# A change to a kernel

A Trainium2 kernel in Tile for eight cores. Each change is traced through the code before it is run; then its result is given, and at the end why.

## The inputs

From the reference program:

~~~python
kernel_name = 'mk_flamingo_gated_d1_seqx_r4_ed549a'
~~~

The reference program's inputs, by name, type and shape, before any split over the cores:

~~~text
x: bfloat16 [4, 512, 256]
ctx_1024: bfloat16 [4, 512, 256]
g_xattn: bfloat16 [1]
g_ffn: bfloat16 [1]
L0_ffn_gate_w: bfloat16 [16, 256]
L0_ffn_up_w: bfloat16 [16, 1024, 256]
L0_ffn_up_b: bfloat16 [16, 1024]
L0_ffn_gw: bfloat16 [16, 1024, 256]
L0_ffn_gb: bfloat16 [16, 1024]
L0_ffn_down_w: bfloat16 [16, 256, 1024]
L0_ffn_down_b: bfloat16 [16, 256]
L0_ffn_sh_gate_w: bfloat16 [512, 256]
L0_ffn_sh_up_w: bfloat16 [512, 256]
L0_ffn_sh_down_w: bfloat16 [256, 512]
~~~

## The kernel

This version passes the check below. Parts that the changes do not touch are left out, as marked.

~~~python
import numpy as np
import ml_dtypes
from contextlib import ExitStack
import concourse.bass as bass
import concourse.tile as tile
from concourse import mybir
F32 = mybir.dt.float32
BF = mybir.dt.bfloat16
I32 = mybir.dt.int32
F16 = mybir.dt.float16
Alu = mybir.AluOpType
Act = mybir.ActivationFunctionType
BIG = 1.0e30
W = 16
SH = (24, 18, 12, 6, 0)
HP = 20
NT = 287
HR = 144
RS = 34
DS = 33
CM = 64
CH = [(0, 32), (32, 96), (96, 160), (160, 224), (224, 288)]
def input_shard_spec():
    b = ("core_a", "core_b")
    e = ("core_a", "core_b", "hbm")
    s = {"x": (b, None, None), "ctx_1024": (b, None, None)}
    for n in ("up_w", "gw", "down_w"):
        s["L0_ffn_" + n] = (e, None, None)
    for n in ("up_b", "gb", "down_b"):
        s["L0_ffn_" + n] = (e, None)
    return s
def apx(t, off, dims, p0=0, np_=None):
    a = t[:]
    ps = a.ap[0][0]
    n = a.ap[0][1] if np_ is None else np_
    return bass.AP(a.tensor, a.offset + p0 * ps + off, [[ps, n]] + dims)
def kernel(tc, ins, outs):
    nc = tc.nc
    with ExitStack() as es:
        body(tc, nc, ins, outs, es)
def body(tc, nc, ins, outs, es):
    def pool(name, bufs=1, **k):
        return es.enter_context(tc.tile_pool(name=name, bufs=bufs, **k))
    PS = bass.MemoryType.PSUM
    cst = pool("cst")
    wtp = pool("wtp")
    dram = pool("dram", space=bass.MemoryType.DRAM)
    V, S, G, T, SP = nc.vector, nc.scalar, nc.gpsimd, nc.tensor, nc.sync
    x, ctx = ins["x"], ins["ctx_1024"]
    big_cm = tc.tile_pool(name="big", bufs=1)
    pre_cm = tc.tile_pool(name="pre", bufs=1)
    big, pre = big_cm.__enter__(), pre_cm.__enter__()
    Ct = cst.tile([128, 4, 256], BF, name="Ct")
    Xt = pre.tile([128, 4, 256], BF, name="Xt")
    identb = cst.tile([128, 128], BF, name="identb")
    gb = cst.tile([128, 2], BF, name="gxb")
    tg = cst.tile([128, 2], F32, name="tg")
    eps = cst.tile([128, 1], F32, name="eps")
    junk = cst.tile([128, 1], F32, name="junk")
    onef = pre.tile([128, 128], F32, name="onef")
    oneh = pre.tile([128, 512], BF, name="oneh")
    R = big.tile([64, NT + 1, RS], F32, name="R")
    mm = big.tile([128, 17, 2, HR], F16, name="mm")
    P = big.tile([128, 18, 1 + HR], F16, name="P")
    E = big.tile([64, 32], I32, name="E")
    M = [big.tile([64, DS], F32, name="M%d" % i) for i in range(2)]
    Db = [pre.tile([64, CM, DS], F32, name="Db%d" % i) for i in range(3)]
    padt = pre.tile([64, 512], F32, name="padt")
    DD = dram.tile([2, 288 + 64, 512], F32, name="DD")
    dd = DD[:]
    s6 = pre.tile([128, 4, 6], F32, name="s6")
    m2 = pre.tile([128, 4, 2], F32, name="m2")
    psum_ = pre.tile([128, 4, 128], F32, name="psum_")
    sqj = pre.tile([128, 256], BF, name="sqj")
    sqs = pre.tile([128, 4], F32, name="sqs")
    qn = pre.tile([128, 2, 4, 3], F32, name="qn")
    ve = pre.tile([128, 4], F32, name="ve")
    rv = pre.tile([128, 4], F32, name="rv")
    sb = pre.tile([128, 4], F32, name="sb")
    pc = pre.tile([128, 2, 3, 4, 3], BF, name="pc")
    er = pre.tile([128, 2, 2, 4, 3], F32, name="er")
    aug = pre.tile([128, 2, 4, 3, 6], BF, name="aug")
    dg = pre.tile([128, 4, 128], F32, name="dg")
    xT = pre.tile([128, 2, 512], BF, name="xT")
    cT = pre.tile([128, 2, 512], BF, name="cT")
    cTr = pre.tile([128, 2, 512], BF, name="cTr")
    xA = pre.tile([18, 512], BF, name="xA")
    cA = pre.tile([18, 512], BF, name="cA")
    cAr = pre.tile([18, 512], BF, name="cAr")
    sB = pre.tile([128, 512], F32, name="sB")
    sB0 = pre.tile([64, 512], F32, name="sB0")
    rows = [pre.tile([128, 512], F32, name="rows%d" % i) for i in range(2)]
    Draw = [pre.tile([64, CM, W], F32, name="Draw%d" % i) for i in range(3)]
    idf = pre.tile([128, 128], F32, name="idf")
    mtp_cm = tc.tile_pool(name="mtp", bufs=1)
    mtp = mtp_cm.__enter__()
    psd_cm = tc.tile_pool(name="psd", bufs=2, space=PS)
    pst_cm = tc.tile_pool(name="pst", bufs=1, space=PS)
    psd, pst = psd_cm.__enter__(), pst_cm.__enter__()
    def mms(p, ck, d, ks):
        r0, r1 = CH[ck]
        n = r1 - r0
        h = 32 if ck == 0 else 64
        for k in ks:
            np_ = 128 if k < 2 else 18
            base = k * 512 if k < 2 else 0
            tA = ((cT, cTr)[d] if k < 2 else (cA, cAr)[d])
            tB = xT if k < 2 else xA
            r = apx(tB, base + (511 if d else 0), [[-1 if d else 1, 512]], 0, np_)
            T.matmul(out=p[h * d:h * d + n], lhsT=apx(tA, base + r0, [[1, n]], 0, np_), rhs=r, start=(k == 0), stop=(k == 2))
    def dout(ck, d, eng):
        r0, r1 = CH[ck]
        n = r1 - r0
        h = 32 if ck == 0 else 64
        dst = bass.AP(dd.tensor, dd.offset + (d * 352 + r0) * 512, [[512, n], [2 * 512 + W, 32], [1, W]])
        eng.dma_start(out=dst, in_=rows[ck % 2][h * d:h * d + n, :].rearrange("p (l j) -> p l j", j=W))
    def din(ck, d, eng):
        r0, r1 = CH[ck]
        n = r1 - r0
        src = bass.AP(dd.tensor, dd.offset + (d * 352 + r0) * 512, [[W, 32], [512, n], [1, W]])
        eng.dma_start(out=Draw[ck % 3][32 * d:32 * d + 32, 0:n, :], in_=src)
    def dcalc(ck):
        p = psd.tile([128, 512], F32, name="pd")
        for d in range(2):
            mms(p, ck, d, range(3))
        o = rows[ck % 2]
        S.activation(out=o[:], in_=p[:], func=Act.Relu, scale=-1.0)
        G.tensor_tensor(out=o[:], in0=o[:], in1=sB[:], op=Alu.mult)
    def dchunk(ck, calc=True):
        if calc:
            dcalc(ck)
        for f in (dout, din):
            for d in range(2):
                f(ck, d, SP)
    def dsqrt(ck):
        r0, r1 = CH[ck]
        n = r1 - r0
        dr, db = Draw[ck % 3], Db[ck % 3]
        for q in range(2):
            S.activation(out=apx(db, q * (DS + 1) + 1, [[2 * DS, n // 2], [2, W]]), in_=apx(dr, q * W, [[2 * W, n // 2], [1, W]]),
                         func=Act.Sqrt)
    def put(E, i, k, n, p, rep):
        o = apx(aug, i * 72 + k, [[6, 12], [1, n]])
        s_ = apx(pc, (i * 3 + p) * 12, [[1, 12], [0 if rep else 12, n]])
        E.tensor_copy(out=o, in_=s_)
    ET = mybir.EngineType
    man = ExitStack()
    man.enter_context(tc.manual_schedule(engines={ET.PE, ET.Activation, ET.SP, ET.DVE}))
    manp = ExitStack()
    manp.enter_context(tc.manual_schedule(engines={ET.Pool}))
    if True:
        SP.dma_start(out=Xt[:], in_=x[0].rearrange("(c p) d -> p c d", p=128))
        S.dma_start(out=identb[:], in_=nc.inline_tensor(np.eye(128).astype(ml_dtypes.bfloat16), name="identb")[:, :])
        S.dma_start(out=Ct[:], in_=ctx[0].rearrange("(c p) d -> p c d", p=128))
        V.memset(eps[:], 1e-5)
        V.memset(oneh[:], 1.0)
        V.memset(onef[:], 1.0)
        S.activation(out=junk[:], in_=eps[:], func=Act.Sqrt)
        G.memset(padt[:], BIG)
        G.memset(R[:, 1:, 0:1], BIG)
# ... lines 161 to 164 left out
        for i, n in enumerate(("g_xattn", "g_ffn")):
            g = ins[n]
            SP.dma_start(out=gb[:, i:i + 1], in_=bass.AP(g[:].tensor, g[:].offset, [[0, 128], [1, 1]]))
        pw = pst.tile([128, 512], F32, name="pw")
        def warm(n):
            for _ in range(n):
                T.matmul(out=pw[:], lhsT=oneh[:, 0:128], rhs=oneh[:], start=True, stop=True)
        ptr = {}
        def transp(i, src):
            for k in range(2):
                ptr[i, k] = p = pst.tile([128, 512], BF, name="ptr%d%d" % (i, k))
                for c in range(4):
                    T.transpose(p[:, c * 128:(c + 1) * 128], src[:, c, k * 128:(k + 1) * 128], identb[:])
# ... lines 178 to 183 left out
        V.tensor_scalar(out=ve[:], in0=m2[:, :, 1], scalar1=1e-5, scalar2=None, op0=Alu.add)
        G.memset(qn[:, 1, :, 2], 1.0)
        for c in range(4):
            if c < 2:
                G.tensor_tensor(out=psum_[:, 2 * c:2 * c + 2, :], in0=Ct[:, 2 * c:2 * c + 2, 0:128], in1=Ct[:, 2 * c:2 * c + 2, 128:256], op=Alu.add)
        S.copy(out=xT[:, 0, :], in_=ptr[0, 0][:])
        S.activation(out=sqj[:], in_=Ct[:, 0, :], func=Act.Square, accum_out=sqs[:, 0:1])
        S.activation(out=qn[:, 0, :, 1], in_=m2[:, :, 1], func=Act.Sqrt, bias=eps[:])
        for c in range(1, 4):
            S.activation(out=sqj[:], in_=Ct[:, c, :], func=Act.Square, accum_out=sqs[:, c:c + 1])
        V.tensor_scalar(out=qn[:, 0, :, 0], in0=m2[:, :, 0], scalar1=-1.0, scalar2=None, op0=Alu.mult)
        V.reciprocal(out=rv[:], in_=ve[:])
        V.tensor_copy(out=xT[:, 1, :], in_=ptr[0, 1][:])
        warm(2)
        transp(1, Ct)
        V.tensor_scalar(out=qn[:, 0, :, 1], in0=qn[:, 0, :, 1], scalar1=-0.5, scalar2=None, op0=Alu.mult)
        V.scalar_tensor_tensor(out=rv[:], in0=rv[:], scalar=256.0, in1=m2[:, :, 1], op0=Alu.mult, op1=Alu.mult)
        V.reciprocal(out=sb[:], in_=qn[:, 0, :, 1])
        V.tensor_tensor(out=qn[:, 0, :, 2], in0=qn[:, 0, :, 1], in1=rv[:], op=Alu.mult)
        V.tensor_reduce(out=qn[:, 1, :, 0], in_=psum_[:], axis=mybir.AxisListType.X, op=Alu.add)
        V.tensor_copy(out=pc[:, 0, 0], in_=qn[:, 0])
        G.tensor_tensor(out=dg[:], in0=apx(idf, 0, [[0, 4], [1, 128]]), in1=apx(sb, 0, [[1, 4], [0, 128]]), op=Alu.mult)
        V.tensor_copy(out=qn[:, 1, :, 1], in_=sqs[:])
        V.tensor_tensor(out=er[:, 0, 0], in0=qn[:, 0], in1=pc[:, 0, 0], op=Alu.subtract)
        V.tensor_copy(out=pc[:, 1, 0], in_=qn[:, 1])
        V.tensor_copy(out=pc[:, 0, 1], in_=er[:, 0, 0])
        V.tensor_tensor(out=er[:, 1, 0], in0=qn[:, 1], in1=pc[:, 1, 0], op=Alu.subtract)
        V.tensor_tensor(out=er[:, 0, 1], in0=er[:, 0, 0], in1=pc[:, 0, 1], op=Alu.subtract)
        V.tensor_copy(out=pc[:, 1, 1], in_=er[:, 1, 0])
        V.tensor_copy(out=pc[:, 0, 2], in_=er[:, 0, 1])
        V.tensor_tensor(out=er[:, 1, 1], in0=er[:, 1, 0], in1=pc[:, 1, 1], op=Alu.subtract)
        put(V, 1, 5, 1, 0, False)
        put(V, 1, 3, 2, 0, False)
        V.tensor_copy(out=pc[:, 1, 2], in_=er[:, 1, 1])
# ... lines 218 to 223 left out
        p0 = [psd.tile([128, 512], F32, name="pd") for d in range(2)]
        warm(2)
        mms(p0[0], 0, 0, (0,))
        psb = pst.tile([128, 512], F32, name="psb")
        T.matmul(out=psb[:], lhsT=onef[:], rhs=dg[:].rearrange("p c n -> p (c n)"), start=True, stop=True)
        S.copy(out=sB0[0:32], in_=psb[0:32])
        S.copy(out=sB0[32:64], in_=apx(psb, 511, [[-1, 512]], 32, 32))
        pa = [pst.tile([128, 512], BF, name="ptr0%d" % i)[0:18] for i in range(2)]
# ... lines 232 to 234 left out
        V.tensor_copy(out=xA[:], in_=pa[0])
        V.tensor_copy(out=cA[:], in_=pa[1])
        V.tensor_copy(out=apx(cAr, 511, [[-1, 512]]), in_=pa[1])
        mms(p0[0], 0, 0, (1,))
        mms(p0[1], 0, 1, (0, 1))
        for d in range(2):
            mms(p0[d], 0, d, (2,))
            V.scalar_tensor_tensor(out=rows[0][32 * d:32 * d + 32], in0=p0[d][32 * d:32 * d + 32], scalar=0.0, in1=sB0[32 * d:32 * d + 32],
                                   op0=Alu.min, op1=Alu.mult)
            dout(0, d, (SP, S)[d])
        S.mul(out=sB[0:64], in_=psb[0:64], mul=-1.0)
        S.mul(out=sB[64:128], in_=apx(psb, 511, [[-1, 512]], 64, 64), mul=-1.0)
# ... lines 247 to 263 left out
        G.memset(Db[2][32:33, :, 0:1], BIG)
        G.memset(mm[64:128, :, :, NT - HR:HR], 0.0)
        dsqrt(1)
        dchunk(2)
    pst_cm.__exit__(None, None, None)
    raw_cm = tc.tile_pool(name="raw", bufs=2)
    psw_cm = tc.tile_pool(name="psw", bufs=2, space=PS)
    raw, psw = raw_cm.__enter__(), psw_cm.__enter__()
    wts, wload = weights(nc, ins, wtp, raw, psw, identb)
    Dkr = {t: Db[ck % 3][:, t - r0, :] for ck, (r0, r1) in enumerate(CH) for t in range(r0, r1)}
    shm = [0] + list(range(31))
    rvm = [31 - i for i in range(32)]
    def scan_y(t):
        V.tensor_tensor_scan(out=R[:, t + 1, 1:34], data0=M[(t // 2) % 2][:], data1=Dkr[t], initial=BIG, op0=Alu.min, op1=Alu.add)
    def scan_z(t):
        V.tensor_tensor_scan(out=R[:, t + 1, 1:34], data0=R[:, t, 0:33], data1=Dkr[t], initial=BIG, op0=Alu.min, op1=Alu.add)
    def pairmin(t):
        V.tensor_tensor(out=apx(M[(t // 2) % 2], 1, [[2, W]]), in0=apx(R, t * RS + 1, [[2, W]]),
                        in1=apx(R, t * RS + 3, [[2, W]]), op=Alu.min)
    def choices(t0, t1):
        n = t1 - t0
        up = apx(R, t0 * RS + 3, [[2, 16], [RS, n]])
        dg = apx(R, t0 * RS + 1, [[2, 16], [RS, n]])
        lf = apx(R, (t0 + 1) * RS + 1, [[2, 16], [RS, n]])
        g = t0 // HR
        mL, mD = (mm[64 * g:64 * g + 64, g:g + 16, k, t0 - HR * g:t1 - HR * g] for k in range(2))
        if t1 == NT:
            tm = [mtp.tile([64, 16, n], F32, name="cmin%d" % i) for i in range(2)]
            V.tensor_tensor(out=tm[0][:], in0=dg, in1=up, op=Alu.min)
            V.tensor_tensor(out=tm[1][:], in0=lf, in1=up, op=Alu.min)
            V.tensor_tensor(out=mL, in0=lf, in1=tm[0][:], op=Alu.is_lt)
            V.tensor_tensor(out=mD, in0=dg, in1=tm[1][:], op=Alu.is_le)
        else:
            f = [mtp.tile([64, 16, 48], F32, name="cf%d" % i, bufs=1) for i in range(3)]
            h = [mtp.tile([64, 16, 48], F16, name="ch%d" % i, bufs=2) for i in range(3)]
            f = [v[:, :, 0:n] for v in f]
            h = [v[:, :, 0:n] for v in h]
            G.tensor_tensor(out=f[1], in0=dg, in1=lf, op=Alu.subtract)
            G.tensor_tensor(out=f[2], in0=up, in1=lf, op=Alu.subtract)
            G.tensor_tensor(out=f[0], in0=dg, in1=up, op=Alu.subtract)
            for i in (1, 2, 0):
                S.activation(out=h[i], in_=f[i], func=Act.Sign)
                S.activation(out=h[i], in_=h[i], func=Act.Relu)
            G.tensor_tensor(out=mL, in0=h[1], in1=h[2], op=Alu.mult)
            G.tensor_tensor(out=h[0], in0=h[0], in1=h[1], op=Alu.add)
            S.activation(out=mD, in_=h[0], func=Act.Relu, scale=-1.0, bias=1.0)
    ends = [48, 96, 144, 192, 232, 254, 270, NT]
    K = None
    pairmin(0)
    scan_y(0)
    t0 = 0
    for t in range(0, NT - 1, 2):
        scan_z(t + 1)
        V.stream_shuffle(out=M[(t // 2 + 1) % 2][:, 0:1], in_=R[:, t + 1, 33:34], mask=shm)
        pairmin(t + 2)
        if t + 3 < NT:
            V.stream_shuffle(out=R[:, t + 3, 0:1], in_=R[:, t + 2, 33:34], mask=shm)
        scan_y(t + 2)
        if t + 2 in (36, 72):
# ... lines 323 to 327 left out
        if t + 2 == 40:
            K = consts(nc, cst, ins, tg)
        if t + 2 == CH[0][1]:
            dsqrt(2)
        if t + 2 in range(54, 190, 12):
            next(wload, None)
        if t + 2 == 150:
            for g in range(2):
                S.copy(out=P[64 * g:64 * g + 64, g, :], in_=K["row"][64 * g:64 * g + 64, :])
            G.memset(P[0:64, 1:18, 0:1], 0.0)
            G.memset(E[:], 0)
        if t + 2 == 232:
            S.activation(out=tg[:], in_=gb[:], func=Act.Tanh)
            S.activation(out=junk[:], in_=eps[:], func=Act.Sqrt)
        if t + 2 in ends:
            choices(t0, t + 2)
            t0 = t + 2
    choices(ends[-2], NT)
    x1 = cst.tile([128, 2, 256], F32, name="x1")
    for cm in (psw_cm, raw_cm, psd_cm, mtp_cm, pre_cm):
        cm.__exit__(None, None, None)
    with ExitStack() as es2:
        def pool2(name, bufs=1, **k):
            return es2.enter_context(tc.tile_pool(name=name, bufs=bufs, **k))
        backtrack(tc, nc, ins, pool2, K, R, mm, Ct, x1, shm, rvm, P, E)
    big_cm.__exit__(None, None, None)
    moe(tc, nc, ins, outs, pool, K, x1, wts, identb, man, manp)
def const(nc, pool, name, arr, dtype=F32, eng=None):
    arr = np.ascontiguousarray(arr)
    t = pool.tile(list(arr.shape), dtype, name=name)
    (eng or nc.gpsimd).dma_start(out=t[:], in_=nc.inline_tensor(arr, name="k_" + name)[tuple(slice(None) for _ in arr.shape)])
    return t
def consts(nc, bt, ins, tg):
    N = NT
    SP, S, G = nc.sync, nc.scalar, nc.gpsimd
    f = np.float32
    K = {}
    def c(name, arr, dtype=F32):
        K[name] = const(nc, bt, name, arr, dtype, SP)
# ... lines 367 to 373 left out
    c("key", np.broadcast_to(key, (64, N + 1)).astype(np.float16), F16)
    kk = 2.0 * np.arange(1, 2 * HR + 1).reshape(2, 1, 1, HR) - np.array([0.0, 1.0]).reshape(1, 1, 2, 1)
    c("key2", np.broadcast_to(kk, (2, 64, 2, HR)).reshape(128, 2, HR).astype(np.float16), F16)
    rw = np.arange(-2, HR - 1)[None, :] + np.repeat([0, HR], 64)[:, None]
    c("row", rw.astype(np.float16), F16)
    so = np.zeros((64, 3), f)
# ... lines 380 to 391 left out
    K["hmask"] = bt.tile([32, 256], F16, name="hmask")
    SP.dma_start(out=K["hmask"][:], in_=hmd[bass.ds(half, 1), :, :].rearrange("o p q -> (o p) q"))
    K["Xo"] = bt.tile([128, 2, 256], BF, name="Xo")
    SP.dma_start(out=K["Xo"][:], in_=ins["x"][0, bass.ds(half * 256, 256), :].rearrange("(c p) d -> p c d", p=128))
    K["tg"] = tg
    identf = const(nc, bt, "identf", np.eye(128, dtype=f), eng=SP)
# ... lines 398 to 404 left out
    K["selA"] = bt.tile([80, 130], BF, name="selA")
# ... lines 406 to 413 left out
    for i in range(6):
        z = 0x4B000000 if i >= 3 else 0
        s_ = SH[i] if i < 5 else 0
        t_, n_ = k_ << s_, np.where(k_ > 0, (k_ << s_) - 1, 0) | 0x80000000
        tb[:, i] = np.stack([z ^ t_, z ^ n_] + [np.full(128, z)] * 3, 1)
# ... lines 419 to 424 left out
    inf = np.zeros((128, 2, 16, 5)); inf[..., 0] = np.arange(128)[:, None, None]; inf[..., 1] = np.arange(16)
    c("info", inf.astype(NB), BF)
    K["identf"] = identf
    K["ones"] = bt.tile([32, 128], F16, name="ones")
    nc.vector.memset(K["ones"][:], 1.0)
    K["junk"] = bt.tile([128, 1], F32, name="junk2")
    K["eps"] = bt.tile([128, 1], F32, name="eps2")
    nc.gpsimd.memset(K["eps"][:], 1e-5)
    K["st"] = bt.tile([128, 2, 6], F32, name="st2")
    K["mv"] = bt.tile([128, 2, 2], F32, name="mv2")
    K["rs"] = bt.tile([128, 2], F32, name="rs2")
    return K
def backtrack(tc, nc, ins, pool, K, R, mm, Ct, x1, shm, rvm, P, E):
    PS = bass.MemoryType.PSUM
    V, S, G, T, SP = nc.vector, nc.scalar, nc.gpsimd, nc.tensor, nc.sync
    bt = pool("bt")
    N = NT
    prio, cw1, cw2, so, codes, ic, hmask, Xo, ones = (K[k] for k in ("prio", "cw1", "cw2", "so", "codes", "ic", "hmask", "Xo", "ones"))
    gx = K["tg"][:, 0:1]
    X = mybir.AxisListType.X
    qq = [bt.tile([128, 2, HR], F16, name="qq%d" % i) for i in range(2)]
    Gt = bt.tile([64, 1 + N], I32, name="Gt")
    hl = bt.tile([64, 2], F32, name="hl")
    br = bt.tile([32, 18], F32, name="br")
    C = bt.tile([32, 36], F32, name="C")
    sq = [bt.tile([32, 32], F32, name="sq%d" % i) for i in range(2)]
    sqt = [bt.tile([32, 32], F32, name="sqt%d" % i) for i in range(2)]
    gm = bt.tile([32, 1], F32, name="gm")
    Wt = bt.tile([32, 36], F32, name="Wt")
    oh = bt.tile([32, 36], F32, name="oh")
    wm = bt.tile([32, 1], F32, name="wm")
    inj = bt.tile([64, 16], F32, name="inj")
    ib = bt.tile([32, 16], F32, name="ib")
    jk = bt.tile([32, 36], F32, name="jk")
    xc = bt.tile([32, 2], F32, name="xc")
    xs = bt.tile([32, 1], F32, name="xs")
    se = bt.tile([128, 3, 16], F32, name="se")
    sx = bt.tile([128, 1], F32, name="sx")
    cu = bt.tile([64, 16, 2, N], F16, name="cu")
    Mx = bt.tile([64, 16, 1 + N], F16, name="Mx")
    Dl = bt.tile([64, 16, 1 + N], F16, name="Dl")
    Ef = bt.tile([64, 32], I32, name="Ef")
    cur = bt.tile([64, 17], F32, name="cur")
    meet = []
    def m(fn, *a, **k):
        meet.append(lambda: fn(*a, **k))
    def allred(i, src, dst, op):
        m(V.tensor_reduce, out=sq[i][:, 0:1], in_=src, axis=X, op=op)
        m(V.transpose, out=sqt[i][:], in_=sq[i][:])
        m(V.tensor_reduce, out=sq[i][0:1, 1:2], in_=sqt[i][0:1, :], axis=X, op=op)
        m(V.stream_shuffle, out=dst, in_=sq[i][:, 1:2], mask=[0] * 32)
    rb = apx(br, 15, [[-1, 16]])
    m(V.stream_shuffle, out=br[:, 0:16], in_=apx(R, N * RS + 3, [[2, 16]], 32, 32), mask=rvm)
    m(V.stream_shuffle, out=br[:, 16:18], in_=apx(R, (N - 1) * RS + 33, [[-RS, 2]], 32, 32), mask=rvm)
    m(V.stream_shuffle, out=hl[:], in_=R[:, N - 1:N + 1, 33], mask=shm)
    m(V.memset, hl[0:1, :], BIG)
    m(V.tensor_tensor, out=C[:, 0:16], in0=apx(R, N * RS + 3, [[2, 16]], 0, 32), in1=rb, op=Alu.add)
    m(V.tensor_tensor, out=C[:, 16:32], in0=apx(R, N * RS + 1, [[2, 16]], 0, 32), in1=rb, op=Alu.add)
    m(V.tensor_tensor, out=C[:, 32:34], in0=hl[0:32, :], in1=br[:, 15:17], op=Alu.add)
    m(V.tensor_tensor, out=C[:, 34:36], in0=hl[0:32, :], in1=br[:, 16:18], op=Alu.add)
    m(V.memset, sq[0][:], BIG)
    m(V.memset, sq[1][:], 0.0)
    allred(0, C[:], gm[:], Alu.min)
    m(V.scalar_tensor_tensor, out=Wt[:], in0=C[:], scalar=gm[:], in1=prio[:], op0=Alu.is_equal, op1=Alu.mult)
    allred(1, Wt[:], wm[:], Alu.max)
    m(V.tensor_scalar, out=oh[:], in0=Wt[:], scalar1=wm[:], scalar2=None, op0=Alu.is_equal)
    m(V.tensor_scalar, out=inj[0:32, :], in0=oh[:, 0:16], scalar1=574.0, scalar2=None, op0=Alu.mult)
    m(V.scalar_tensor_tensor, out=jk[:], in0=oh[:], scalar=1.0, in1=cw1[:], op0=Alu.mult, op1=Alu.mult, accum_out=xc[:, 0:1])
    m(V.scalar_tensor_tensor, out=jk[:], in0=oh[:], scalar=1.0, in1=cw2[:], op0=Alu.mult, op1=Alu.mult, accum_out=xc[:, 1:2])
    m(V.tensor_tensor, out=ib[:], in0=apx(oh, 15, [[-1, 16]]), in1=apx(oh, 31, [[-1, 16]]), op=Alu.add)
    m(V.scalar_tensor_tensor, out=inj[0:32, 0:15], in0=oh[:, 17:32], scalar=574.0, in1=inj[0:32, 0:15], op0=Alu.mult, op1=Alu.add)
    m(V.stream_shuffle, out=xs[:], in_=xc[:, 0:1], mask=list(range(1, 32)) + [0])
    m(V.tensor_scalar, out=ib[:], in0=ib[:], scalar1=574.0, scalar2=None, op0=Alu.mult)
    m(V.tensor_tensor, out=ib[:, 15:16], in0=ib[:, 15:16], in1=xc[:, 1:2], op=Alu.add)
    m(V.tensor_tensor, out=inj[0:32, 15:16], in0=inj[0:32, 15:16], in1=xs[:], op=Alu.add)
    m(V.stream_shuffle, out=inj[32:64, :], in_=ib[:], mask=rvm)
    m(V.tensor_tensor, out=se[64:128], in0=apx(inj, 0, [[0, 3], [1, 16]]), in1=codes[:], op=Alu.is_equal)
    m(V.tensor_copy, out=Dl[:, 1:16, N], in_=inj[:, 0:15])
    m(V.memset, Dl[:, 0, N:N + 1], 0.0)
    LH = bt.tile([64, 2, 16], F32, name="LH")
    LB = bt.tile([32, 2, 16], F32, name="LB")
    idl = bt.tile([64, 16], F32, name="idl")
    LP = bt.tile([32, 2, 16], F16, name="LP")
    rh = bt.tile([32, 2, 16, 16], F16, name="rh")
    for j in range(12, -1, -4):
        for g in range(2):
            n = N - HR if g else HR
            G.tensor_tensor(out=cu[:, j:j + 4, :, HR * g:HR * g + n], in0=mm[64 * g:64 * g + 64, j + g:j + g + 4, :, 0:n],
                            in1=apx(K["key2"], 0, [[0, 4], [HR, 2], [1, n]], 64 * g, 64), op=Alu.mult)
    G.memset(Mx[:, :, 0:1], 0.0)
    for j in range(17):
        p0, p1 = (64 if j == 16 else 0), (64 if j == 0 else 128)
        q = qq[j % 2]
        def one():
            if meet:
                meet.pop(0)()
        one()
        V.tensor_tensor(out=q[p0:p1], in0=mm[p0:p1, j], in1=apx(P, j * (1 + HR) + 1, [[-1, 2], [1, HR]], p0, p1 - p0), op=Alu.mult)
        if j:
            V.tensor_copy(out=P[64:128, j + 1, 0:1], in_=P[0:64, j, HR:HR + 1])
        one()
        if j == 16:
            V.tensor_copy(out=Gt[:, 1:1 + HR], in_=P[0:64, 16, 1:1 + HR])
        V.tensor_tensor_scan(out=P[p0:p1, j + 1, 1:1 + HR], data0=q[p0:p1, 0, :], data1=q[p0:p1, 1, :], initial=P[p0:p1, j + 1, 0:1], op0=Alu.max, op1=Alu.max)
    V.scalar_tensor_tensor(out=se[64:128], in0=se[64:128], scalar=1.0, in1=apx(P, 2 * (1 + HR) + N - HR - 2, [[1, 3], [1 + HR, 16]], 64, 64), op0=Alu.mult, op1=Alu.mult, accum_out=sx[64:128])
    V.tensor_copy(out=Gt[:, 1 + HR:1 + N], in_=P[64:128, 17, 1:1 + N - HR])
    V.tensor_copy(out=Gt[:, 0:1], in_=sx[64:128])
    for f_ in meet:
        f_()
    for ds_, eng, last, keep in (((0,), SP, 1, HP), ((1,), S, 1, HP), ((0, 1), T, HP + 1, 32)):
        e = [0, 0]
        for s in range(31, last - 1, -1):
            for d in ds_:
                q = 32 * d + s
                v = nc.values_load(Gt[q:q + 1, bass.ds(e[d], 1)], engines=[eng.engine], min_val=0, max_val=N,
                                   skip_runtime_bounds_check_because="the table holds rows 0..N by construction")
                if s <= keep:
                    eng.store(E[32 * d:32 * d + 1, s - 1:s], v)
                e[d] = v
    for j in range(15, -1, -1):
        V.tensor_tensor_scan(out=Mx[:, j, 1:1 + N], data0=cu[:, j, 0, :], data1=cu[:, j, 1, :], initial=0.0, op0=Alu.max, op1=Alu.max)
        (G if j > 2 else V).tensor_tensor(out=Dl[:, j, 0:N], in0=Mx[:, j, 1:1 + N], in1=Mx[:, j, 0:N], op=Alu.subtract)
    V.tensor_copy(out=idl[0:1, 0:1], in_=Dl[0:1, 3, 0:1])
    V.transpose(out=Ef[:], in_=E[:])
    V.scalar_tensor_tensor(out=cur[:, 16:17], in0=Ef[:, 0:1], scalar=2.0, in1=inj[:, 15:16], op0=Alu.mult, op1=Alu.add)
    psm = pool("psm", space=PS)
    dum = psm.tile([128, 384], F32, name="dum")
    def warm(n, t_=None):
        for i in range(n):
            if i == 0 and t_ is not None:
                T.matmul(out=dum[:, 0:288], lhsT=K["row"][0:64, 0:128], rhs=t_[:], start=True, stop=True)
            T.matmul(out=dum[:], lhsT=K["oneb"][:], rhs=K["blkb"][:, 0].rearrange("p a b -> p (a b)"), start=True, stop=True)
    for j in range(15, -1, -1):
        jk2 = bt.tile([64, 1 + N], F16, name="jk2" if j not in (15, 4) else "jk%d" % j)
# ... lines 559 to 562 left out
        jk3 = jk2
        V.scalar_tensor_tensor(out=jk2[:], in0=K["key"][:], scalar=cur[:, j + 1:j + 2], in1=Dl[:, j, :], op0=Alu.is_le, op1=Alu.mult, accum_out=cur[:, j:j + 1])
    V.tensor_scalar(out=idl[:], in0=cur[:, 1:17], scalar1=0.5, scalar2=so[:, 2:3], op0=Alu.is_lt, op1=Alu.mult)
    V.tensor_scalar(out=LH[:], in0=apx(cur, 0, [[1, 2], [1, 16]]), scalar1=so[:, 0:1], scalar2=so[:, 1:2], op0=Alu.mult, op1=Alu.add)
    V.tensor_tensor(out=LH[:, 0, :], in0=LH[:, 0, :], in1=idl[:], op=Alu.add)
    V.stream_shuffle(out=LB[:], in_=apx(LH, 15, [[16, 2], [-1, 16]], 32, 32), mask=rvm)
    V.tensor_tensor(out=LP[:, 0, :], in0=LH[0:32, 0, :], in1=LB[:, 1, :], op=Alu.min)
    V.tensor_tensor(out=LP[:, 1, :], in0=LH[0:32, 1, :], in1=LB[:, 0, :], op=Alu.max)
    V.tensor_tensor(out=rh[:], in0=apx(LP, 0, [[16, 2], [0, 16], [1, 16]]), in1=apx(hmask, 0, [[0, 2], [1, 256]]), op=Alu.mult)
    pb = psm.tile([128, 2, 256], F32, name="pb")
    T.matmul(out=pb[:], lhsT=ones[:], rhs=rh[:].rearrange("p a q j -> p (a q j)"), start=True, stop=True)
    warm(4)
    lim = bt.tile([128, 2, 256], F16, name="lim")
    S.copy(out=lim[:, 0, :], in_=pb[:, 0, :])
    S.copy(out=lim[:, 1, :], in_=pb[:, 1, :])
    ge = bt.tile([128, 4, 2, 256], BF, name="ge")
    p = [psm.tile([128, 256], F32, name="pe%d" % k) for k in range(2)]
    def lo_(c):
        V.tensor_scalar(out=ge[:, c, 0, :], in0=lim[:, 0, :], scalar1=ic[:, c:c + 1], scalar2=None, op0=Alu.is_le)
    for c in range(4):
        if c == 0:
            lo_(0)
            lo_(1)
        elif c > 1:
            lo_(c)
        V.tensor_scalar(out=ge[:, c, 1, :], in0=lim[:, 1, :], scalar1=ic[:, c:c + 1], scalar2=-1.0, op0=Alu.is_lt, op1=Alu.mult)
        for a_ in range(2):
            for k in range(2):
                T.matmul(out=p[k][:], lhsT=ge[:, c, a_, 128 * k:128 * k + 128], rhs=Ct[:, c, :], start=(c == 0 and a_ == 0), stop=(c == 3 and a_ == 1))
    warm(11)
    st, mv, rs = K["st"], K["mv"], K["rs"]
    def x1_(k):
        V.scalar_tensor_tensor(out=x1[:, k, :], in0=p[k][:], scalar=gx, in1=Xo[:, k, :], op0=Alu.mult, op1=Alu.add)
    def bn_(k):
        V.bn_stats(out=st[:, k, :], in_=x1[:, k, :])
    def ag_(k):
        V.bn_aggr(out=mv[:, k, :], in_=st[:, k, :])
    def ve_(k):
        S.activation(out=rs[:, k:k + 1], in_=mv[:, k, 1:2], func=Act.Sqrt, bias=K["eps"][:])
    for f_, k in ((x1_, 0), (x1_, 1), (bn_, 0), (bn_, 1), (ag_, 0), (ag_, 1), (ve_, 0), (ve_, 1)):
        f_(k)
    S.activation(out=K["junk"][:], in_=K["eps"][:], func=Act.Sigmoid)
    for k in range(2):
        V.reciprocal(out=rs[:, k:k + 1], in_=rs[:, k:k + 1])
NB = ml_dtypes.bfloat16
def weights(nc, ins, wtp, raw, psw, identb):
    S, T, Q = nc.scalar, nc.tensor, nc.sync
    w = {}
    w["up"] = wtp.tile([128, 2, 2, 1024], BF, name="upT")
    w["g"] = wtp.tile([128, 2, 2, 1024], BF, name="gT")
    w["dn"] = wtp.tile([128, 2, 8, 256], BF, name="dnT")
    w["sg"] = wtp.tile([128, 2, 512], BF, name="sgT")
    w["su"] = wtp.tile([128, 2, 512], BF, name="suT")
    w["sd"] = wtp.tile([128, 4, 256], BF, name="sdT")
    w["gate"] = wtp.tile([128, 2, 80], F32, name="gateT")
    w["b"] = wtp.tile([128, 2, 2, 8], F32, name="biasf")
    w["db"] = wtp.tile([128, 2, 256], BF, name="dnb")
    bb = wtp.tile([128, 2, 2, 8], BF, name="biasb")
    def load():
        def tr(dst, src, n):
            p = psw.tile([128, 1024], BF, name="pw")
            for i, b in enumerate(src):
                T.transpose(p[:, 128 * i:128 * i + 128], b, identb[:])
            S.copy(out=dst, in_=p[:, 0:128 * n])
        def rawt():
            return raw.tile([128, 2, 8, 256], BF, name="raw")
        ru, rg = rawt(), rawt()
        Q.dma_start(out=ru[:], in_=ins["L0_ffn_up_w"][:, :, :].rearrange("e (c p) d -> p e c d", p=128))
        Q.dma_start(out=rg[:], in_=ins["L0_ffn_gw"][:, :, :].rearrange("e (c p) d -> p e c d", p=128))
        with nc.allow_non_contiguous_dma("per-feature biases"):
            Q.dma_start(out=bb[:, 0], in_=ins["L0_ffn_up_b"][:, :].rearrange("e (c p) -> p e c", p=128))
            Q.dma_start(out=bb[:, 1], in_=ins["L0_ffn_gb"][:, :].rearrange("e (c p) -> p e c", p=128))
        db = ins["L0_ffn_down_b"][:, :]
        Q.dma_start(out=w["db"][:], in_=bass.AP(db.tensor, db.offset, [[0, 128], [256, 2], [1, 256]]))
        rga = raw.tile([16, 256], BF, name="rga", bufs=1)
        Q.dma_start(out=rga[:], in_=ins["L0_ffn_gate_w"][:, :])
        yield
        for key, r in (("up", ru), ("g", rg)):
            for e in range(2):
                for k in range(2):
                    tr(w[key][:, e, k, :], [r[:, e, c, 128 * k:128 * k + 128] for c in range(8)], 8)
                if e == 0:
                    yield
            if key == "up":
                rd = rawt()[:].rearrange("p e (k c) f -> p e k (c f)", k=2)
                Q.dma_start(out=rd, in_=ins["L0_ffn_down_w"][:, :, :].rearrange("e (k p) f -> p e k f", p=128))
            else:
                rsh = rawt()[:].rearrange("p e (a c) f -> p (e a) c f", a=2)
                for i, name in enumerate(("L0_ffn_sh_gate_w", "L0_ffn_sh_up_w")):
                    Q.dma_start(out=rsh[:, i], in_=ins[name][:, :].rearrange("(c p) d -> p c d", p=128))
                rsd = rsh[:, 2].rearrange("p (k c) f -> p k (c f)", k=2)
                Q.dma_start(out=rsd, in_=ins["L0_ffn_sh_down_w"][:, :].rearrange("(k p) f -> p k f", p=128))
            yield
        for e in range(2):
# ... lines 657 to 664 left out
        p = psw.tile([128, 1024], BF, name="pw")
# ... lines 666 to 670 left out
        S.copy(out=w["b"][:], in_=bb[:])
    return w, load()
def moe(tc, nc, ins, outs, pool, K, x1, w, identb, man, manp):
    from concourse.kernels.custom_comms.mesh import tile_mesh_allgather_device, tile_mesh_alltoall_device
    PS = bass.MemoryType.PSUM
    V, S, G, T, SP = nc.vector, nc.scalar, nc.gpsimd, nc.tensor, nc.sync
    grp = [list(range(8))]
    mo = pool("mo")
    identf, selA, blkb, tabs, c23, trib, oneb, io256, io2k, info = (K[k] for k in ("identf", "selA", "blkb", "tabs", "c23", "trib", "oneb", "io256", "io2k", "info"))
    gf = K["tg"][:, 1:2]
    mv, rs = K["mv"], K["rs"]
    hf = mo.tile([128, 2, 256], F32, name="hf")
    hb = mo.tile([128, 2, 256], BF, name="hb")
    for c in range(2):
        V.tensor_scalar(out=hf[:, c, :], in0=x1[:, c, :], scalar1=mv[:, c, 0:1], scalar2=rs[:, c:c + 1], op0=Alu.subtract, op1=Alu.mult)
    hall = mo.tile([128, 16, 256], BF, name="hall")
    sall = mo.tile([80, 8, 256], BF, name="sall")
    hT = mo.tile([128, 2, 256], F32, name="hT")
    hTb = mo.tile([128, 2, 256], BF, name="hTb")
    so = mo.tile([80, 256], F32, name="so")
    s1 = mo.tile([80, 256], F32, name="s1")
    F = mo.tile([80, 256], BF, name="F")
    psh_cm = tc.tile_pool(name="psh", bufs=1, space=PS)
    psh = psh_cm.__enter__()
    if True:
        p = [psh.tile([128, 256], F32, name="pht%d" % k) for k in range(2)]
# ... lines 697 to 699 left out
        V.tensor_copy(out=hT[:, 0], in_=p[0][:])
        S.copy(out=hT[:, 1], in_=p[1][:])
        for k in range(2):
            V.tensor_copy(out=hTb[:, k], in_=hT[:, k])
        V.tensor_copy(out=hb[:], in_=hf[:])
        q = psh.tile([80, 256], F32, name="plg")
        for k in range(2):
            T.matmul(out=q[:], lhsT=w["gate"][:, k, :], rhs=hT[:, k, :], start=(k == 0), stop=(k == 1))
        S.activation(out=so[:], in_=q[:], func=Act.Sigmoid)
        top = [t_[:].bitcast(BF).rearrange("p (f two) -> p f two", two=2)[:, :, 1] for t_ in (so, s1)]
        V.tensor_tensor(out=s1[:], in0=so[:], in1=top[0], op=Alu.subtract)
        S.copy(out=F[0:32], in_=top[0][0:32])
        V.tensor_tensor(out=F[64:80], in0=s1[64:80], in1=top[1][64:80], op=Alu.subtract)
        S.copy(out=F[32:64], in_=top[1][32:64])
# ... lines 714 to 717 left out
    th = mo.tile([128, 5], I32, name="th")
    nx = mo.tile([128, 5], I32, name="nx")
    cD = mo.tile([128, 1], F32, name="cD")
    cA = mo.tile([128, 1], F32, name="cA")
    ind = mo.tile([128, 3], BF, name="ind")
    o5 = mo.tile([1, 3], BF, name="o5")
    jkA = mo.tile([128, 1024], BF, name="jkA")
    scT = mo.tile([128, 2, 16], F32, name="scT")
    sel = mo.tile([128, 2, 16], BF, name="sel")
    ex = mo.tile([128, 2, 16], BF, name="ex")
    slot = mo.tile([128, 2, 16], F32, name="slot")
    zz = mo.tile([128, 16], F32, name="zz")
    rsd = mo.tile([128, 2, 16], F32, name="rsd")
    shh = mo.tile([128, 4, 256], BF, name="shh")
    su = mo.tile([128, 4, 256], BF, name="su")
    sg = mo.tile([128, 4, 256], BF, name="sg")
    ga = [mo.tile([128, 2, 256], F32, name="ga%d" % i) for i in range(2)]
    G.memset(o5[:], 1.0)
    V.tensor_copy(out=th[:], in_=tabs[:, 0])
# ... lines 737 to 739 left out
    ptB_cm = tc.tile_pool(name="ptB", bufs=1, space=PS)
    ptB = ptB_cm.__enter__()
    pB = [ptB.tile([128, 1024], F32, name="pB%d" % i) for i in range(2)]
    def fill(n, dum):
        for _ in range(n):
            T.matmul(out=dum, lhsT=oneb[:], rhs=blkb[:, 0].rearrange("p a b -> p (a b)"), start=True, stop=True)
    with tc.tile_pool(name="pss", bufs=2, space=PS) as pss:
        for c2 in range(2):
            pg = pss.tile([128, 2, 256], F32, name="psg")
            pu = pss.tile([128, 2, 256], F32, name="psu")
# ... lines 750 to 754 left out
            a = ga[c2]
            S.activation(out=a[:], in_=pg[:], func=Act.Sigmoid)
            S.copy(out=su[:, 2 * c2:2 * c2 + 2, :], in_=pu[:])
            V.tensor_tensor(out=sg[:, 2 * c2:2 * c2 + 2, :], in0=pg[:], in1=a[:], op=Alu.mult)
        fill(5, pB[1][:, 0:384])
    sv = sall[:].rearrange("p r t -> p (r t)")
    with tc.tile_pool(name="pst2", bufs=1, space=PS) as pt:
        for c in (0, 2, 1, 3):
            T.matmul(out=pB[c // 2][:, 512 * (c % 2):512 * (c % 2) + 512], lhsT=selA[:, 0:128], rhs=sv[:, 512 * c:512 * c + 512], start=True, stop=True)
        ptk = pt.tile([128, 16, 2], F32, name="ptk")
        for c in range(16):
            T.matmul(out=ptk[:, c, :], lhsT=sv[:, 128 * c:128 * c + 128], rhs=selA[:, 128:130], start=True, stop=True)
        dum = pt.tile([128, 384], F32, name="dum")
        fill(5, dum[:])
        pos = {}
        def upd(i):
            V.scalar_tensor_tensor(out=th[:, 3:5], in0=pos[i][:].bitcast(I32), scalar=SH[i] if i < 2 else 0, in1=nx[:, 3:5], op0=Alu.logical_shift_left, op1=Alu.bitwise_xor)
        for i in range(5):
            jkD = mo.tile([128, 1024], BF, name="jkD", bufs=2)
            V.tensor_scalar(out=jkD[:], in0=pB[0][:], scalar1=th[:, 0:1].bitcast(F32), scalar2=256.0, op0=Alu.is_ge, op1=Alu.add, accum_out=cD[:])
            S.activation(out=jkA[:], in_=pB[1][:], func=Act.Sign, bias=th[:, 1:2].bitcast(F32), accum_out=cA[:])
            if i:
                upd(i - 1)
            V.tensor_tensor(out=nx[:, 3:5], in0=th[:, 3:5], in1=tabs[:, i + 1, 3:5], op=Alu.bitwise_xor)
            if i < 4:
                V.tensor_tensor(out=nx[:, 0:3], in0=apx(th, 2, [[0, 3]]), in1=tabs[:, i + 1, 0:3], op=Alu.bitwise_xor)
            V.scalar_tensor_tensor(out=ind[:], in0=apx(cA, 0, [[0, 3]]), scalar=-0.5, in1=apx(cD, 0, [[0, 3]]), op0=Alu.mult, op1=Alu.is_le)
            if i == 0:
                V.tensor_copy(out=scT[:], in_=ptk[:].rearrange("p c e -> p e c"))
# ... lines 784 to 789 left out
            if i == 3:
                V.tensor_copy(out=info[:, :, :, 4], in_=rsd[:])
            wv = max(0, i - 1) % 3 if i in (2, 3) else 0
            pn = pt.tile([128, 3], F32, name="pn")
            po = pt.tile([128, 2], F32, name="po")
# ... lines 795 to 801 left out
            fill(7, dum[:])
            sh = SH[i] if i < 2 else 0
            if i < 4:
                V.scalar_tensor_tensor(out=th[:, 0:3], in0=pn[:].bitcast(I32), scalar=sh, in1=nx[:, 0:3], op0=Alu.logical_shift_left, op1=Alu.bitwise_xor)
            pos[i] = po
        upd(4)
        V.tensor_tensor(out=sel[:], in0=scT[:], in1=apx(th, 3, [[1, 2], [0, 16]]).bitcast(F32), op=Alu.is_ge)
        for e in range(2):
            V.tensor_tensor_scan(out=ex[:, e, 1:16], data0=sel[:, e, 0:15], data1=zz[:, 0:15], initial=0.0, op0=Alu.add, op1=Alu.add)
        psl = pt.tile([128, 2, 16], F32, name="ptk")
        T.matmul(out=psl[:], lhsT=trib[:], rhs=sel[:], start=True, stop=False)
        T.matmul(out=psl[:], lhsT=oneb[:], rhs=ex[:], start=False, stop=True)
        V.tensor_copy(out=slot[:], in_=psl[:])
        S.activation(out=cA[:], in_=cD[:], func=Act.Silu)
    ptB_cm.__exit__(None, None, None)
    Sm = mo.tile([128, 16, 2, 256], BF, name="Sm")
    xg = mo.tile([128, 2, 512], BF, name="xg")
    tk = mo.tile([128, 4, 5], F32, name="tk")
    tid = mo.tile([128, 4], F32, name="tid")
    scs = mo.tile([128, 4], F32, name="scs")
    ST = mo.tile([128, 4, 2048], BF, name="ST")
    hc = mo.tile([128, 2, 8, 256], BF, name="hc")
    eo = mo.tile([128, 4, 256], BF, name="eo")
    dbs = mo.tile([128, 4, 256], F32, name="dbs")
    gb = [mo.tile([128, 256], F32, name="gb%d" % i) for i in range(2)]
    pg2_cm, psf_cm = tc.tile_pool(name="psg2", bufs=1, space=PS), tc.tile_pool(name="psf", bufs=2, space=PS)
    pg2, psf = pg2_cm.__enter__(), psf_cm.__enter__()
    if True:
        pk = [pg2.tile([128, 512], F32, name="pxg%d" % k) for k in range(2)]
# ... lines 831 to 835 left out
        V.tensor_tensor(out=shh[:], in0=sg[:], in1=su[:], op=Alu.mult)
        for e in range(2):
            for k in range(2):
                (S.copy if k == 0 else V.tensor_copy)(out=xg[:, k, 256 * e:256 * e + 256], in_=pk[k][:, 256 * e:256 * e + 256])
        man.close()
        def upgate(e):
            for c in range(8):
                pg = psf.tile([128, 256], F32, name="pfg")
                pu = psf.tile([128, 256], F32, name="pfu")
                for k in range(2):
                    T.matmul(out=pg[:], lhsT=w["g"][:, e, k, 128 * c:128 * c + 128], rhs=xg[:, k, 256 * e:256 * e + 256], start=(k == 0), stop=(k == 1))
                for k in range(2):
                    T.matmul(out=pu[:], lhsT=w["up"][:, e, k, 128 * c:128 * c + 128], rhs=xg[:, k, 256 * e:256 * e + 256], start=(k == 0), stop=(k == 1))
                a = gb[c % 2]
                S.activation(out=a[:], in_=pg[:], func=Act.Silu, bias=w["b"][:, 1, e, c:c + 1])
                V.scalar_tensor_tensor(out=hc[:, e, c, :], in0=pu[:], scalar=w["b"][:, 0, e, c:c + 1], in1=a[:], op0=Alu.add, op1=Alu.mult)
        def down(e):
            for hh in range(2):
                po = psf.tile([128, 256], F32, name="pfo")
                for c in range(8):
                    T.matmul(out=po[:], lhsT=hc[:, e, c, 128 * hh:128 * hh + 128], rhs=w["dn"][:, e, c, :], start=(c == 0), stop=(c == 7))
                gq = 2 * e + hh
                V.scalar_tensor_tensor(out=eo[:, gq, :], in0=po[:], scalar=scs[:, gq:gq + 1], in1=dbs[:, gq, :], op0=Alu.mult, op1=Alu.add)
        upgate(0)
        p = pg2.tile([128, 4, 128], F32, name="pxg0")
# ... lines 861 to 864 left out
        V.tensor_copy(out=tk[:], in_=p[:, :, 0:5])
        V.scalar_tensor_tensor(out=tid[:], in0=tk[:, :, 1], scalar=128.0, in1=tk[:, :, 0], op0=Alu.mult, op1=Alu.add)
        V.tensor_tensor(out=scs[:], in0=tk[:, :, 4], in1=tk[:, :, 3], op=Alu.add)
        V.tensor_tensor(out=scs[:], in0=scs[:], in1=tk[:, :, 2], op=Alu.add)
        for gq in range(4):
            S.activation(out=dbs[:, gq, :], in_=w["db"][:, gq // 2, :], func=Act.Copy, scale=scs[:, gq:gq + 1])
        upgate(1)
        for gq in range(4):
# ... lines 873 to 876 left out
    part = [mo.tile([128, 8, b - a], BF, name="part%d" % i) for i, (c, a, b) in enumerate(pcs)]
    rcv = [mo.tile([128, 8, b - a], BF, name="rcv%d" % i) for i, (c, a, b) in enumerate(pcs)]
    fin = [mo.tile([128, 8, 256], BF, name="fin%d" % c) for c in range(2)]
    fo = [mo.tile([128, b - a], BF, name="fo%d" % i) for i, (c, a, b) in enumerate(pcs)]
    of = outs[0][:, :, :].flatten().rearrange("(r c p d) -> c p r d", r=8, c=2, p=128)
    with tc.manual_schedule(engines={mybir.EngineType.PE}):
        pz = []
        for i, (c, a, b) in enumerate(pcs):
            pz.append((pg2, pg2, psf)[i].tile([128, b - a], F32, name=("pxg0", "pxg1", "pfo")[i]))
# ... lines 886 to 888 left out
        for i, (c, a, b) in enumerate(pcs):
            m = 512 // (b - a)
            for r in range(0, 8, m):
                p = psf.tile([128, m, b - a], F32, name=("pfg", "pfu")[n_ev % 2])
                for u in range(m):
                    for gq in range(4):
                        T.matmul(out=p[:, u, :], lhsT=ST[:, gq, 256 * (r + u) + 128 * c:256 * (r + u) + 128 * c + 128], rhs=eo[:, gq, a:b], start=(gq == 0), stop=(gq == 3))
                (S.copy if n_ev % 2 == 0 else V.tensor_copy)(out=part[i][:, r:r + m, :], in_=p[:])
                n_ev += 1
            tile_mesh_alltoall_device(tc, rcv[i][:], part[i][:], replica_groups=grp, stream=i)
# ... lines 899 to 909 left out
~~~

## The check

Each version is built for the chip and then run in the instruction-level simulator with its race detector on. The run must end, and the outputs must be finite and agree with the reference within bounds. A version can fail by a data race, a semaphore race, a deadlock, NaN or inf, wrong values, a read of memory that it has not written, or a refusal by the build. The simulator fills memory that was never written with NaN and refuses most reads of bytes that still belong to an earlier tile. Tile gives a tile its slot at its first write; tiles of one tag take their slots in the order in which the code first writes them, while other ready work may be reordered; a deadlock over slots is found when the kernel is built.

## Change 1, to the kernel above

~~~diff
--- before.py
+++ after.py
@@ -133,12 +133,12 @@
             for d in range(2):
                 f(ck, d, SP)
     def dsqrt(ck):
-        r0, r1 = CH[ck]
-        n = r1 - r0
+        n = CH[ck][1] - CH[ck][0]
         dr, db = Draw[ck % 3], Db[ck % 3]
-        for q in range(2):
-            S.activation(out=apx(db, q * (DS + 1) + 1, [[2 * DS, n // 2], [2, W]]), in_=apx(dr, q * W, [[2 * W, n // 2], [1, W]]),
-                         func=Act.Sqrt)
+        for a, b in ((0, 8), (8, n)) if ck == 0 else ((0, n),):
+            for q in range(2):
+                S.activation(out=apx(db, (a + q) * DS + q + 1, [[2 * DS, (b - a) // 2], [2, W]]), in_=apx(dr, (a + q) * W, [[2 * W, (b - a) // 2], [1, W]]),
+                             func=Act.Sqrt)
     def put(E, i, k, n, p, rep):
         o = apx(aug, i * 72 + k, [[6, 12], [1, n]])
         s_ = apx(pc, (i * 3 + p) * 12, [[1, 12], [0 if rep else 12, n]])
@@ -288,11 +288,11 @@
         g = t0 // HR
         mL, mD = (mm[64 * g:64 * g + 64, g:g + 16, k, t0 - HR * g:t1 - HR * g] for k in range(2))
         if t1 == NT:
-            tm = [mtp.tile([64, 16, n], F32, name="cmin%d" % i) for i in range(2)]
-            V.tensor_tensor(out=tm[0][:], in0=dg, in1=up, op=Alu.min)
-            V.tensor_tensor(out=tm[1][:], in0=lf, in1=up, op=Alu.min)
-            V.tensor_tensor(out=mL, in0=lf, in1=tm[0][:], op=Alu.is_lt)
-            V.tensor_tensor(out=mD, in0=dg, in1=tm[1][:], op=Alu.is_le)
+            tm = [big.tile([64, 16, n], F32, name="cmin%d" % i) for i in range(2)]
+            return [lambda: V.tensor_tensor(out=tm[0][:], in0=dg, in1=up, op=Alu.min),
+                    lambda: V.tensor_tensor(out=tm[1][:], in0=lf, in1=up, op=Alu.min),
+                    lambda: V.tensor_tensor(out=mL, in0=lf, in1=tm[0][:], op=Alu.is_lt),
+                    lambda: V.tensor_tensor(out=mD, in0=dg, in1=tm[1][:], op=Alu.is_le)]
         else:
             f = [mtp.tile([64, 16, 48], F32, name="cf%d" % i, bufs=1) for i in range(3)]
             h = [mtp.tile([64, 16, 48], F16, name="ch%d" % i, bufs=2) for i in range(3)]
@@ -342,14 +342,14 @@
         if t + 2 in ends:
             choices(t0, t + 2)
             t0 = t + 2
-    choices(ends[-2], NT)
+    lastc = choices(ends[-2], NT)
     x1 = cst.tile([128, 2, 256], F32, name="x1")
     for cm in (psw_cm, raw_cm, psd_cm, mtp_cm, pre_cm):
         cm.__exit__(None, None, None)
     with ExitStack() as es2:
         def pool2(name, bufs=1, **k):
             return es2.enter_context(tc.tile_pool(name=name, bufs=bufs, **k))
-        backtrack(tc, nc, ins, pool2, K, R, mm, Ct, x1, shm, rvm, P, E)
+        backtrack(tc, nc, ins, pool2, K, R, mm, Ct, x1, shm, rvm, P, E, lastc)
     big_cm.__exit__(None, None, None)
     moe(tc, nc, ins, outs, pool, K, x1, wts, identb, man, manp)
 def const(nc, pool, name, arr, dtype=F32, eng=None):
@@ -434,7 +434,7 @@
     K["mv"] = bt.tile([128, 2, 2], F32, name="mv2")
     K["rs"] = bt.tile([128, 2], F32, name="rs2")
     return K
-def backtrack(tc, nc, ins, pool, K, R, mm, Ct, x1, shm, rvm, P, E):
+def backtrack(tc, nc, ins, pool, K, R, mm, Ct, x1, shm, rvm, P, E, lastc):
     PS = bass.MemoryType.PSUM
     V, S, G, T, SP = nc.vector, nc.scalar, nc.gpsimd, nc.tensor, nc.sync
     bt = pool("bt")
@@ -506,11 +506,6 @@
     idl = bt.tile([64, 16], F32, name="idl")
     LP = bt.tile([32, 2, 16], F16, name="LP")
     rh = bt.tile([32, 2, 16, 16], F16, name="rh")
-    for j in range(12, -1, -4):
-        for g in range(2):
-            n = N - HR if g else HR
-            G.tensor_tensor(out=cu[:, j:j + 4, :, HR * g:HR * g + n], in0=mm[64 * g:64 * g + 64, j + g:j + g + 4, :, 0:n],
-                            in1=apx(K["key2"], 0, [[0, 4], [HR, 2], [1, n]], 64 * g, 64), op=Alu.mult)
     G.memset(Mx[:, :, 0:1], 0.0)
     for j in range(17):
         p0, p1 = (64 if j == 16 else 0), (64 if j == 0 else 128)
@@ -518,14 +513,27 @@
         def one():
             if meet:
                 meet.pop(0)()
-        one()
+        if j:
+            one()
+        else:
+            lastc[0]()
         V.tensor_tensor(out=q[p0:p1], in0=mm[p0:p1, j], in1=apx(P, j * (1 + HR) + 1, [[-1, 2], [1, HR]], p0, p1 - p0), op=Alu.mult)
         if j:
             V.tensor_copy(out=P[64:128, j + 1, 0:1], in_=P[0:64, j, HR:HR + 1])
         one()
+        if j == 0:
+            lastc[1]()
         if j == 16:
             V.tensor_copy(out=Gt[:, 1:1 + HR], in_=P[0:64, 16, 1:1 + HR])
         V.tensor_tensor_scan(out=P[p0:p1, j + 1, 1:1 + HR], data0=q[p0:p1, 0, :], data1=q[p0:p1, 1, :], initial=P[p0:p1, j + 1, 0:1], op0=Alu.max, op1=Alu.max)
+        if j == 0:
+            lastc[2]()
+            lastc[3]()
+            for jj in range(12, -1, -4):
+                for g in range(2):
+                    n = N - HR if g else HR
+                    G.tensor_tensor(out=cu[:, jj:jj + 4, :, HR * g:HR * g + n], in0=mm[64 * g:64 * g + 64, jj + g:jj + g + 4, :, 0:n],
+                                    in1=apx(K["key2"], 0, [[0, 4], [HR, 2], [1, n]], 64 * g, 64), op=Alu.mult)
     V.scalar_tensor_tensor(out=se[64:128], in0=se[64:128], scalar=1.0, in1=apx(P, 2 * (1 + HR) + N - HR - 2, [[1, 3], [1 + HR, 16]], 64, 64), op0=Alu.mult, op1=Alu.mult, accum_out=sx[64:128])
     V.tensor_copy(out=Gt[:, 1 + HR:1 + N], in_=P[64:128, 17, 1:1 + N - HR])
     V.tensor_copy(out=Gt[:, 0:1], in_=sx[64:128])
~~~

### Trace

**1. The hunks in order.**
- `dsqrt`: the chunk-0 square root goes from two to four ScalarE activations, split at row 8. It touches `Draw[0]`, `Db[0]`.
- `choices`, branch `t1 == NT`: the two `cmin` tiles move from `mtp` to `big`, and four VectorE operations become lambdas that are returned.
- `body`: `lastc` takes the returned list and is passed to `backtrack`.
- `backtrack`, before the loop: eight GpSimd multiplies into `cu` are removed.
- `backtrack`, loop: at j=0 the first `one()` becomes `lastc[0]()`, `lastc[1]()` follows the second `one()`, and after the scan come `lastc[2]`, `lastc[3]` and the eight multiplies under index `jj`.

**2. `dsqrt` indices.** The old start was `q * (DS + 1) + 1`, which is q·33+q+1. The new one is `(a + q) * DS + q + 1`, equal at a=0.
- For a=0, b=8: q=0 starts at 1 and covers rows 0, 2, 4, 6; q=1 starts at 35 and covers rows 1, 3, 5, 7.
- For a=8, b=32: count 12. q=0 starts at 265 (row 8, column 1), q=1 at 299 (row 9, column 2). The last row for q=1 is 9+22=31, its last column 2+30=32, inside DS=33.
- The source starts at `(a + q) * W`, 128 and 144 for a=8, with row step 32. That reads rows 8, 10, … and 9, 11, ….

Together the four writes cover the same elements as the old two. For other chunks the tuple `((0, n),)` gives one trip with a=0, b=n, which is the old form. The conditional expression in the `for` header parses as intended.

**3. Can a scan run ahead of the second part?** `scan_y(t)` and `scan_z(t)` read `Dkr[t]`, a slice of `Db[0]` for t below 32. Dependencies come from tile access history, so a scan of row 8 or later waits on the later activations. The call of `dsqrt(0)` is in left-out lines, but whatever its place, the same bytes are written inside that one call. No ordering is lost here.

**4. Is the deferred branch reached once, with the right numbers?** The loop is `range(0, NT - 1, 2)`, so t+2 runs 2, 4, …, 286. NT=287 is odd and never equals t+2, so `t1 == NT` arises only from `choices(ends[-2], NT)`, that is t0=270, n=17. Then g = 270//144 = 1, and mL, mD are `mm[64:128, 1:17, k, 126:143]`. The lambdas close over locals of that single call (`tm`, `dg`, `up`, `lf`, `mL`, `mD`), and none is rebound afterwards. The other calls return None and their results are dropped.

**5. Are `R` and the tiles alive when the lambdas run?** They run after `pre_cm`, `mtp_cm`, `raw_cm` and the PSUM pools have exited. `R`, `mm` and now `tm` belong to `big`, and `big_cm.__exit__` follows `backtrack`. Left in `mtp`, the tiles would have outlived their pool; the move to `big` prevents that. `tm` takes its slot at its first write, in `lastc[0]`. Writing an earlier pool's tile after later pools opened also occurs with `x1` in `cst`, first written in `backtrack`.

Space: each `tm` is 16·17·4 = 1088 bytes per partition. During the scans `mtp` shrinks by what `big` gains. During `backtrack` the addition is about 2.2 KiB, after `pre` alone has released three `Db` of 8448 bytes and three `Draw` of 4096. Growth is small.

**6. Does j=0 use any entry of `mm` not yet written?** At j=0, p0=0 and p1=64, so `q[0:64]` reads `mm[0:64, 0]`. The deferred writes are on partitions 64 to 127, columns 1 to 16. They are disjoint, and the chunks ending by 144 filled the partitions below 64. The scan at j=0 writes `P[0:64, 1, 1:145]` from `q`. Neither needs the last chunk.

At j=1, p1=128 and the multiply reads `mm[0:128, 1]`, including `mm[64:128, 1, :, 126:143]`. `lastc[2]` and `lastc[3]` are issued at the end of trip 0, before this read. VectorE issue order alone would not make that read safe: the Trainium skill's VectorE page warns that a same-engine read after write can be stale without a semaphore. Tile tracks that dependency and emits the wait, so the order holds. At j=16 everything concerned is long written.

**7. Order among the four lambdas.** `lastc[0]` writes `tm[0]` and `lastc[1]` writes `tm[1]`. `lastc[2]` reads `tm[0]` and `lf`; `lastc[3]` reads `tm[1]` and `dg`. Each temporary is written before it is read. The inputs `R` rows 270 to 287 were finished by the scans, and no later statement in `backtrack` writes `R`. Both inputs of each operation start at partition 0, so they share a quadrant; the VectorE page's hang condition, two SBUF inputs starting in different quadrants, does not apply. The output's start at 64 is not an input.

**8. The moved GpSimd multiplies.** At jj=12, g=1, the read is `mm[64:128, 13:17, :, 0:143]`, which contains the deferred columns 126 to 142. At jj=0, g=0, it is `mm[0:64, 0:4, :, 0:144]`. All eight are traced after `lastc[3]`, so Tile records the dependency of the g=1 reads on those VectorE writes. Had they stayed before the loop they would have missed the last 17 columns. The slices of `cu` are disjoint: jj = 12, 8, 4, 0 give 16 entries, and columns 0:144 plus 144:287 cover N=287. The first reader of `cu` is the `Mx` scan after the j loop. `jj` keeps the loop's `j` intact, and the local `n` is not used elsewhere in that loop. Operands are the same SBUF operands as before, legal for GpSimd.

**9. Could in-order queues now form a cycle?** GpSimd runs the `Mx` memset, then the multiplies, which wait on VectorE's `lastc[3]`. That VectorE operation waits on `R` and `tm`. GpSimd's and ScalarE's earlier `choices` work precedes it and needs no `cu`. VectorE first needs the multiplies at the `Mx` scans, later in its own order. Every edge points forward.

**10. The lost `one()`: are any deferred operations left behind?** Count of `meet`:
- shuffles, memset and four `C` adds: 8
- two `sq` memsets: 10
- first `allred`: 14; `Wt`: 15; second `allred`: 19
- `oh`: 20; first `inj`: 21; two `jk`: 23; `ib`: 24; `inj` add: 25; `xs`: 26
- two more `ib`: 28; `inj` 15:16: 29; shuffle to `inj[32:64]`: 30
- `se`: 31; `Dl` copy: 32; `Dl` memset: 33

Pops before the change were 34; now they are 1 + 16·2 = 33. The last is popped by the second `one()` at j=16. So `se` (number 31) is complete in trace order before the `scalar_tensor_tensor` on `se[64:128]` after the loop. The drain `for f_ in meet` has nothing left. A shortfall of one would have put only the `Dl` memset after it, yet none occurs.

**11. Weighing.** The riskiest new access is the read of `mm[64:128, ..., 126:143]` by the j=1 multiply and by `cu`. It is closed by `lastc[2]()` and `lastc[3]()` standing at the end of trip 0, ahead of both. Pool lifetime is closed by `big.tile(...)`. What remains is builder behaviour about late slots in `big`, which the printed `x1` case makes a small risk. The forecast is that the version passes.

Verdict before the run: it passes the check (chance of passing: 92 in 100).

### Result

The version passed the check.

## Why change 1 passed

A near version read memory that it had not written, or went out of bounds:

~~~text
concourse.bass_interp.WorkerFailure: Worker process crashed during simulation: 1 (exit code 1), 2 (exit code 1), 3 (exit code 1), 4 (exit code 1), 5 (exit code 1), 6 (exit code 1), 7 (exit code 1), 8 (exit code 1)
Worker 1 raised RuntimeError: Attempt to read data for sbuf tensor mm_118 (id: 16) accessed memory that's partially uninitialized
(The other workers' errors are in this exception's `raised`, and on stderr.)
~~~

From that version to this one:

~~~diff
--- before.py
+++ after.py
@@ -507,9 +507,4 @@
     LP = bt.tile([32, 2, 16], F16, name="LP")
     rh = bt.tile([32, 2, 16, 16], F16, name="rh")
-    for j in range(12, -1, -4):
-        for g in range(2):
-            n = N - HR if g else HR
-            G.tensor_tensor(out=cu[:, j:j + 4, :, HR * g:HR * g + n], in0=mm[64 * g:64 * g + 64, j + g:j + g + 4, :, 0:n],
-                            in1=apx(K["key2"], 0, [[0, 4], [HR, 2], [1, n]], 64 * g, 64), op=Alu.mult)
     G.memset(Mx[:, :, 0:1], 0.0)
     for j in range(17):
@@ -535,4 +530,9 @@
             lastc[2]()
             lastc[3]()
+            for jj in range(12, -1, -4):
+                for g in range(2):
+                    n = N - HR if g else HR
+                    G.tensor_tensor(out=cu[:, jj:jj + 4, :, HR * g:HR * g + n], in0=mm[64 * g:64 * g + 64, jj + g:jj + g + 4, :, 0:n],
+                                    in1=apx(K["key2"], 0, [[0, 4], [HR, 2], [1, n]], 64 * g, 64), op=Alu.mult)
     V.scalar_tensor_tensor(out=se[64:128], in0=se[64:128], scalar=1.0, in1=apx(P, 2 * (1 + HR) + N - HR - 2, [[1, 3], [1 + HR, 16]], 64, 64), op0=Alu.mult, op1=Alu.mult, accum_out=sx[64:128])
     V.tensor_copy(out=Gt[:, 1 + HR:1 + N], in_=P[64:128, 17, 1:1 + N - HR])
~~~

The change defers the four VectorE operations that fill the last 17 rows of the direction masks, `mm[64:128, 1:17, :, 126:143]`, into trip 0 of the `backtrack` loop. The place most easily broken is the set of GpSimd multiplies that build `cu` from `mm`: at `jj=12`, `g=1` the operand is `mm[64:128, 13:17, :, 0:143]`, which includes the deferred columns.

Tile's dependencies follow the order in which the code traces accesses, so a read traced before its write does not wait for it. In this version the multiplies stand after `lastc[3]()`, and the `g=1` ones, which read those columns, therefore wait for `lastc[2]` and `lastc[3]`.

The near version differs only in that the multiplies stayed before `for j in range(17):`, ahead of all four lambdas. Its message says that a read of `mm_118` is "partially uninitialized". It names no instruction, but those multiplies are the only differing lines, and their `g=1` reads cover columns 126 to 142 that nothing had yet written.

The other reader, the `q` multiply, needs these columns only from j=1, after both lambdas; at j=0 it reads `mm[0:64, 0]`. The temporaries `tm` moved to `big`, which is still open during `backtrack`.

On a chip. No chip run of this version is shown, and a pass in the simulator leaves that open.

The trace in hindsight. The forecast was right. Step 8 decided it: it placed the multiplies after `lastc[3]` and stated that before the loop they would miss the last 17 columns, which the near version's run bears out.
Step 10's list of 33 operations recounts correctly, and `se` is popped before its use after the loop. Its "Pops before the change were 34" is loose: there were 34 calls of `one()`, of which `if meet:` lets only 33 pop; the 33 calls that remain still empty the list. Step 5 is slightly off in two details: two tiles of 1088 bytes are 2176 bytes, nearer 2.1 KiB than "about 2.2 KiB", and `tm[1]` takes its slot at its own first write, in `lastc[1]`. None of this alters the forecast.
The call of `dsqrt(0)` is left out of the print, and step 3 argued without its place. The pass settles step 11's doubt about late slots in `big`.

To carry over. When writes are deferred into later code under Tile, list every reader of those bytes, on all engines, and check that each is traced after the deferred write, including readers that stood between the old and the new place.
